# A change to a kernel

A Trainium2 kernel in Tile. Each change is traced through the code before it is run; then its result is given, and at the end why.

## The inputs

From the reference program:

~~~python
kernel_name = 'mk_conv_preact_d2_conv_nchw512_ad2af8'
~~~

The reference program's inputs, by name, type and shape:

~~~text
x: float32 [8, 512, 32, 32]
L0_conv_cv1_w: float32 [512, 512, 1, 1]
L0_conv_cv1_bn: float32 [4, 512]
L0_conv_cv2_w: float32 [512, 1024, 1, 1]
L0_conv_cv2_bn: float32 [4, 512]
L0_conv_m_cv1_w: float32 [2, 256, 256, 3, 3]
L0_conv_m_cv1_bn: float32 [2, 4, 256]
L0_conv_m_qkv_w: float32 [2, 768, 256, 1, 1]
L0_conv_m_rw: float32 [2, 1, 4, 64, 1, 32]
L0_conv_m_rh: float32 [2, 1, 4, 64, 32, 1]
L0_conv_m_cv2_w: float32 [2, 256, 256, 1, 1]
L0_conv_m_cv2_bn: float32 [2, 4, 256]
L1_conv_dw_w: float32 [512, 1, 3, 3]
L1_conv_dw_b: float32 [512]
L1_conv_bn1_g: float32 [512]
L1_conv_bn1_b: float32 [512]
L1_conv_bn1_m: float32 [512]
L1_conv_bn1_v: float32 [512]
L1_conv_pw_w: float32 [512, 512, 1, 1]
L1_conv_pw_b: float32 [512]
L1_conv_bn2_g: float32 [512]
L1_conv_bn2_b: float32 [512]
L1_conv_bn2_m: float32 [512]
L1_conv_bn2_v: float32 [512]
~~~

## The kernel

This version passes the check below. Parts that the changes do not touch are left out, as marked.

~~~python
from contextlib import ExitStack
import concourse.bass as bass
import concourse.tile as tile
from concourse import mybir
from concourse._compat import with_exitstack
from concourse.masks import make_identity
F32 = mybir.dt.float32
AF = mybir.ActivationFunctionType
ALU = mybir.AluOpType
AX = mybir.AxisListType
P = 128
B, C, F = 8, 512, 32
HW = F * F
KC = C // P
C2 = 256
HEADS, HD = 4, 64
GROUP = 16
NBN = 24
BN0, BN1, BN2, BN3, BN4, BN5 = 0, 4, 8, 12, 16, 20
V_BN, V_AB, V_DW, V_RW, V_RH = 0, 96, 104, 140, 268
V_N = 396
LIMIT = 1e20
PITCH = F // 4 + 1
NWORK = 11
NRING = 4
class InOrder:
    def __init__(self, tc, engine):
        self.tc, self.engine, self.last = tc, engine, None
    def __getattr__(self, name):
        method = getattr(self.engine, name)
        def call(*args, **kwargs):
            made = method(*args, **kwargs)
            if self.last is not None:
                how = mybir.DependencyInfo(
                    mybir.DependencyClass.NoSync, mybir.DependencyReason.DATA
                )
                self.tc.add_manual_dep(made.ins, self.last, how, reason="in_order")
            self.last = made.ins.name
            return made
        return call
class Engines:
    def __init__(self, tc):
        nc = tc.nc
        self.tensor, self.vector = InOrder(tc, nc.tensor), InOrder(tc, nc.vector)
        self.scalar, self.sync = InOrder(tc, nc.scalar), InOrder(tc, nc.sync)
        self.gpsimd = nc.gpsimd
@with_exitstack
def fast_kernel(
# ... lines 49 to 61 left out
):
    nc = Engines(tc)
    const = ctx.enter_context(tc.tile_pool(name="const", bufs=1))
    workp = ctx.enter_context(tc.tile_pool(name="work", bufs=NWORK))
    ringp = ctx.enter_context(tc.tile_pool(name="ring", bufs=NRING))
    dram = ctx.enter_context(tc.tile_pool(name="dram", bufs=1, space=bass.MemoryType.DRAM))
    small = ctx.enter_context(tc.tile_pool(name="small", bufs=4))
    ps_big = ctx.enter_context(tc.tile_pool(name="ps_big", bufs=2, space=bass.MemoryType.PSUM))
    ps_acc = ctx.enter_context(tc.tile_pool(name="ps_acc", bufs=3, space=bass.MemoryType.PSUM))
    ps_mm = ctx.enter_context(tc.tile_pool(name="ps_mm", bufs=1, space=bass.MemoryType.PSUM))
    def const_tile(shape, name):
        return const.tile(shape, F32, tag=name, name=name)
    def work_tile(name):
        return workp.tile([P, HW], F32, tag="work", name=name)
    def big_tile(name):
        return ps_big.tile([P, 2, 512], F32, tag="big", name=name)
    def bank_tile(name):
        return ps_acc.tile([P, 512], F32, tag="acc", name=name)
    pt = [const_tile([P, HW], f"pt{c}") for c in range(KC)]
    x_all = const_tile([P, KC, HW], "xt")
    xt = [x_all[:, c, :] for c in range(KC)]
    h_all = const_tile([P, KC, HW], "ht")
    ht = [h_all[:, c, :] for c in range(KC)]
    def load_chunk(dst, b, c):
        nc.sync.dma_start(dst[c], x[b, c * P : (c + 1) * P, :])
    def load(dst, b):
        for c in range(KC):
            load_chunk(dst, b, c)
# ... lines 90 to 93 left out
    nc.scalar.dma_start(g_sb, gmat)
    w1_sb = const_tile([P, KC, C], "w1_sb")
    nc.scalar.dma_start(w1_sb, w1)
    wm2_sb = const_tile([P, 2, 2, C2], "wm2_sb")
    wpw_sb = const_tile([P, KC, C], "wpw_sb")
    y0 = const_tile([P, 2, HW], "y0")
    yp = [const_tile([P, 4, 2, F, PITCH], f"yp{l}") for l in range(2)]
    z = const_tile([P, 2, HW], "z")
    qy = const_tile([P, 2, HW], "qy")
    kr = const_tile([P, 2, HW], "kr")
    vt = const_tile([P, HW // P, C2], "vt")
    u_dram = [
        [dram.tile([P, 2, 4, 2, P], F32, tag=f"u{l}_{i}", name=f"u{l}") for i in range(6)]
        for l in range(2)
    ]
    raw = [[t.rearrange("p a b -> p (a b)")[:, : 6 * C2] for t in (qy, kr, vt)]]
    spare = h_all.rearrange("p a b -> p (a b)")
    raw.append([spare[:, i * 6 * C2 : (i + 1) * 6 * C2] for i in range(2)])
    raw[1].append(x_all.rearrange("p a b -> p (a b)")[:, : 6 * C2])
    def load_raw(l, dy):
        nc.sync.dma_start(raw[l][dy], wm1[:, l, 3 * dy : 3 * dy + 3])
    for dy in range(3):
        load_raw(0, dy)
    ones = const_tile([P, 32], "ones")
    nc.gpsimd.memset(ones, 1.0)
    rng = const_tile([P, B * 2 * HEADS], "rng")
    rng_used = [0]
    mhalf = const_tile([P, NBN], "mhalf")
    nc.gpsimd.memset(mhalf, -0.5)
    for t in yp:
        nc.gpsimd.memset(t, 0.0)
    bn = v_sb[:, V_BN : V_BN + 4 * NBN].rearrange("p (f n) -> p f n", n=NBN)
    sc = const_tile([P, NBN], "sc")
    bi = const_tile([P, NBN], "bi")
    nc.vector.tensor_scalar(sc[:, :BN4], bn[:, 3, :BN4], 1e-3, None, ALU.add)
    nc.vector.tensor_scalar(sc[:, BN4:], bn[:, 3, BN4:], 1e-5, None, ALU.add)
    nc.gpsimd.tensor_tensor(sc, sc, mhalf, ALU.pow)
    nc.vector.tensor_tensor(sc, sc, bn[:, 0, :], ALU.mult)
    nc.vector.tensor_tensor(bi, bn[:, 2, :], sc, ALU.mult)
    nc.vector.tensor_tensor(bi, bn[:, 1, :], bi, ALU.subtract)
    ab = const_tile([P, 8], "ab")
    nc.vector.tensor_tensor(ab, v_sb[:, V_AB : V_AB + 8], sc[:, BN4:], ALU.mult)
    nc.vector.tensor_tensor(bi[:, BN4:], bi[:, BN4:], ab, ALU.add)
    sc12 = const_tile([P, 4], "sc12")
    nc.vector.tensor_scalar(sc12, sc[:, BN2 : BN2 + 4], -1.0 / 12.0, None, ALU.mult)
    dw = v_sb[:, V_DW : V_DW + 9 * KC].rearrange("p (c t) -> p c t", t=9)
    rw = v_sb[:, V_RW : V_RW + 4 * F].rearrange("p (l m w) -> p l m w", l=2, w=F)
    rh = v_sb[:, V_RH : V_RH + 4 * F].rearrange("p (l m h) -> p l m h", l=2, h=F)
    def act(o, i, func, n):
        nc.scalar.activation(o, i, func, bias=bi[:, n : n + 1], scale=sc[:, n : n + 1])
    def img(ap):
        return ap.rearrange("p (h w) -> p h w", w=F)
    def flat(ps):
        return ps.rearrange("p n f -> p (n f)")
    def by_phase(ap):
        return ap.rearrange("p (h t r) -> p r h t", t=F // 4, r=4)
    def phases(ap):
        return ap.rearrange("p (r h t) -> p r h t", h=F, t=F // 4)
    def rows(ap):
        return ap.rearrange("p (q t) -> p q t", t=F // 4)
    def inner(t, m):
        return t[:, :, m, :, : F // 4]
    def kc2(ap):
        return ap.rearrange("p (m c) -> p m c", m=2)
    def pump(bg, n=1):
        for _ in range(min(n, len(bg))):
            piece = bg.pop(0)
            if piece is None:
                return
            piece()
    def flush(bg):
        while bg:
            pump(bg, len(bg))
    PAIRS = ((1, 2), (3, 4), (0, 5))
    def transform_weights(l):
        tt, stt = nc.vector.tensor_tensor, nc.vector.scalar_tensor_tensor
        planes = {}
        def halves(t):
            return kc2(t[:, : 2 * C2]), kc2(t[:, 2 * C2 :])
        def along_rows(j, dy):
            g = [kc2(raw[l][dy][:, 2 * C2 * t : 2 * C2 * (t + 1)]) for t in range(3)]
            t = planes[j, dy] = work_tile("uplane")
            p, q = halves(t)
            if j == 2:
                nc.scalar.mul(p, g[0], 1.5)
                nc.scalar.mul(q, g[2], 6.0)
                return
            a, _ = halves(work_tile("wtmp"))
            if j == 0:
                tt(a, g[0], g[2], ALU.add)
                tt(p, a, g[1], ALU.add)
                tt(q, a, g[1], ALU.subtract)
            else:
                stt(a, g[2], 4.0, g[0], ALU.mult, ALU.add)
                stt(p, g[1], 2.0, a, ALU.mult, ALU.add)
                stt(q, g[1], -2.0, a, ALU.mult, ALU.add)
        def store(j, c, t):
            for m in range(2):
                src = t.rearrange("p (i m x) -> p i m x", i=2, m=2)[:, :, m]
                dst = u_dram[l][2 * j + m][:, :, c].rearrange("p i k o -> p i (k o)")
                nc.sync.dma_start(dst, src)
        def inner_rows(j):
            t = work_tile("ucomp")
            tt(t, planes[j, 0], planes[j, 2], ALU.add)
            u = work_tile("ucomp")
            tt(u, t, planes[j, 1], ALU.add)
            store(j, 1, u)
            tt(t, t, planes[j, 1], ALU.subtract)
            store(j, 2, t)
        def outer_rows(j):
            for c, dy in ((0, 0), (3, 2)):
                t = planes.pop((j, dy))
                nc.scalar.mul(t, t, 2.0)
                store(j, c, t)
        work = []
        for j in range(3):
            work += [lambda j=j, dy=dy: along_rows(j, dy) for dy in range(3)]
            work += [lambda j=j: inner_rows(j), lambda j=j: outer_rows(j)]
        return work
    def ring_sources():
        for b in range(B):
            for l in range(2):
                for i in range(6):
                    yield u_dram[l][i].rearrange("p a b c d -> p (a b c d)"), 2048
                yield wqkv[:, l].rearrange("p k o -> p (k o)"), 1536
            for m in range(KC):
                yield w2[:, :, m * P : (m + 1) * P], 1024
# ... lines 221 to 223 left out
    def ring_load(n=1):
        for _ in range(n):
            if len(sources) <= held[0]:
                held[1] += bool(held[0])
                continue
            src = sources.pop(0)
            t = ringp.tile([P, 2048], F32, tag="ring", name="wring")
            o = t[:, : src[1]]
            if src[1] == 1024:
                o = o.rearrange("p (k o) -> p k o", o=P)
            nc.sync.dma_start(o, src[0])
            ring.append(t)
    class Weights:
        def __enter__(self):
            return ring.pop(0)
        def __exit__(self, *_):
            ring_load()
    def group_norm(src, dst, chunks):
        n = len(chunks)
        mv = small.tile([P, n, 2], F32, tag=f"mv{n}", name="mv", bufs=2)
        gm, rs, nb = (
            small.tile([P, n], F32, tag=f"{t}{n}", name=t, bufs=2) for t in ("gm", "rs", "nb")
        )
        def stats(i, c):
            st = small.tile([P, 2, 6], F32, tag="st", name="st")
            for h in range(2):
                nc.vector.bn_stats(st[:, h, :], src[c][:, h * 512 : (h + 1) * 512])
            nc.vector.bn_aggr(mv[:, i, :], st)
        d = small.tile([P, n], F32, tag=f"d{n}", name="d", bufs=2)
        def means():
            pm = ps_mm.tile([P, 512], F32, tag="mm", name="pm")
            nc.tensor.matmul(pm[:, :n], g_sb, mv[:, :, 0], start=True, stop=True)
            nc.vector.tensor_copy(gm, pm[:, :n])
            nc.vector.tensor_tensor(d, mv[:, :, 0], gm, ALU.subtract)
            nc.vector.tensor_tensor(d, d, d, ALU.mult)
            nc.vector.tensor_tensor(d, d, mv[:, :, 1], ALU.add)
        def deviations():
            pv = ps_mm.tile([P, 512], F32, tag="mm", name="pv")
            nc.tensor.matmul(pv[:, :n], g_sb, d, start=True, stop=True)
            nc.vector.tensor_scalar(rs, pv[:, :n], 1e-5, None, ALU.add)
            nc.gpsimd.tensor_tensor(rs, rs, mhalf[:, :n], ALU.pow)
            nc.vector.scalar_tensor_tensor(nb, gm, -1.0, rs, ALU.mult, ALU.mult)
        def apply(i, c):
            nc.scalar.activation(
                dst(c), src[c], AF.Identity, bias=nb[:, i : i + 1], scale=rs[:, i : i + 1]
            )
        work = [lambda i=i, c=c: stats(i, c) for i, c in enumerate(chunks)]
        work += [means, deviations]
        work += [lambda i=i, c=c: apply(i, c) for i, c in enumerate(chunks)]
        return work
    def layer1_front():
        norm = {}
        def normed(c):
            norm[c] = work_tile("xn")
            return norm[c]
        gn = [group_norm(xt, normed, chunks) for chunks in ((0, 1), (2, 3))]
        def before(c):
            gn[c // 2][4 + c % 2]()
            nc.scalar.mul(ht[c], norm[c], dw[:, c, 4:5])
        def tap(c, t):
            dst, src = img(ht[c]), img(norm[c])
            dy, dx = t // 3 - 1, t % 3 - 1
            o = dst[:, max(0, -dy) : F - max(0, dy), max(0, -dx) : F - max(0, dx)]
            i = src[:, max(0, dy) : F - max(0, -dy), max(0, dx) : F - max(0, -dx)]
            nc.vector.scalar_tensor_tensor(o, i, dw[:, c, t : t + 1], o, ALU.mult, ALU.add)
        def relu(c):
            norm.pop(c)
            act(ht[c], ht[c], AF.Relu, BN4 + c)
        def prune(c):
            keep = small.tile([P, 1], F32, tag="keep", name="keep")
            nc.vector.tensor_reduce(keep, ht[c], AX.X, ALU.max)
            nc.vector.tensor_scalar(keep, keep, 4.0, None, ALU.is_ge)
            nc.gpsimd.tensor_scalar(ht[c], ht[c], keep, 1.0, ALU.mult, ALU.mult)
        taps = []
        for c in range(KC):
            taps += [lambda c=c, t=t: tap(c, t) for t in range(9) if t != 4]
            taps[-1] = lambda c=c, last=taps[-1]: (last(), relu(c))
            if c:
                taps.insert(9 * c, lambda c=c: prune(c - 1))
        taps.append(lambda: prune(KC - 1))
        return gn[0][:4], gn[1][:4], [lambda c=c: before(c) for c in range(KC)], taps
    def layer1_back(b):
        box = {}
        def half(m, n):
            ps = bank_tile("ps_pw")
            for k in range(KC):
                nc.tensor.matmul(
                    ps,
                    wpw_sb[:, k, m * P : (m + 1) * P],
                    ht[k][:, n * 512 : (n + 1) * 512],
                    start=(k == 0),
                    stop=(k == KC - 1),
                )
            if n == 0:
                box[m] = work_tile("pw")
            act(box[m][:, n * 512 : (n + 1) * 512], ps, AF.Relu, BN5 + m)
        def finish(m):
            w = box.pop(m)
            keep = small.tile([P, 1], F32, tag="keep2", name="keep2")
            nc.vector.tensor_reduce(keep, w, AX.X, ALU.max)
            nc.vector.tensor_scalar(keep, keep, 1e-3, None, ALU.is_ge)
            nc.vector.scalar_tensor_tensor(xt[m], w, keep, xt[m], ALU.mult, ALU.add)
            nc.sync.dma_start(out[b, m * P : (m + 1) * P, :], xt[m])
        halves = [lambda m=m, n=n: half(m, n) for m in range(KC) for n in range(2)]
        return halves, [lambda m=m: finish(m) for m in range(KC)]
    def cv1():
        open_ = {}
        def first(m, ks):
            if m not in open_:
                open_[m] = big_tile("ps_cv1")
            ps = open_[m]
            for k in ks:
                for n in range(2):
                    nc.tensor.matmul(
                        ps[:, n, :],
                        w1_sb[:, k, m * P : (m + 1) * P],
                        pt[k][:, n * 512 : (n + 1) * 512],
                        start=(k == 0),
                        stop=(k == KC - 1),
                    )
            if ks[-1] == KC - 1:
                act(inner(yp[0], m - 2), by_phase(flat(ps)), AF.Silu, BN0 + m)
        def half(m, n):
            ps = bank_tile("ps_y0")
            for k in range(KC):
                nc.tensor.matmul(
                    ps,
                    w1_sb[:, k, m * P : (m + 1) * P],
                    pt[k][:, n * 512 : (n + 1) * 512],
                    start=(k == 0),
                    stop=(k == KC - 1),
                )
            dst = phases(y0[:, m, :])[:, :, n * 16 : n * 16 + 16]
            act(dst, by_phase(ps), AF.Silu, BN0 + m)
        return (
            [lambda m=m, ks=ks: first(m, ks) for m in (2, 3) for ks in ((0, 1), (2, 3))],
            [lambda m=m, n=n: half(m, n) for m in range(2) for n in range(2)],
        )
    def conv3(l, fill, early, ends_work):
# ... lines 363 to 365 left out
        def tap(r, off):
            n = 2 * F * PITCH
            a = yf[:, r * n + off : (r + 1) * n + off]
            return a.rearrange("p (q t) -> p q t", t=PITCH)[:, :, :n8]
        d = [tap(3, -1), tap(0, 0), tap(1, 0), tap(2, 0), tap(3, 0), tap(0, 1)]
        keep = {}
        def temps():
            t = work_tile("vtmp")
            return rows(t[:, :512]), rows(t[:, 512:])
        comps = [t.rearrange("p a b -> p (a b)") for t in (kr, vt, qy)]
        def component(j, c):
            return comps[j][:, c * 512 : (c + 1) * 512]
        def along_rows(j):
# ... lines 379 to 392 left out
            else:
                c, e = keep.pop("ce")
                g, h = temps()
                tt(g, d[0], d[2], ALU.subtract)
# ... lines 397 to 400 left out
        def across_rows(j, pair):
            x = pair.rearrange("p (q i y t) -> p q i y t", q=4, y=2, t=n8)
            o = [component(j, c).rearrange("p (q i t) -> p q i t", q=4, t=n8) for c in range(4)]
            tt(o[1], x[:, :, :, 0], x[:, :, :, 1], ALU.add)
            tt(o[2], x[:, :, :, 1], x[:, :, :, 0], ALU.subtract)
            last = F // 2 - 1
            tt(o[0][:, :, 1:], x[:, :, :last, 1], x[:, :, 1:, 1], ALU.subtract)
            nc.scalar.mul(o[0][:, :, 0], x[:, :, 0, 1], -1.0)
            tt(o[3][:, :, :last], x[:, :, :last, 0], x[:, :, 1:, 0], ALU.subtract)
            nc.scalar.copy(o[3][:, :, last], x[:, :, last, 0])
        def products(j):
            ps = big_tile("ps_c3")
            place = {1: 0, 0: 1, 2: 2, 3: 3}
            with Weights() as wt:
                u = wt.rearrange("p (i c k o) -> p i c k o", i=2, c=4, k=2)
                for c in (1, 2, 0, 3):
                    for i in range(2):
                        at = place[c] * 256 + i * P
                        for k in range(2):
                            nc.tensor.matmul(
                                flat(ps)[:, at : at + P],
                                u[:, i, c, k, :],
                                component(j, c)[:, (2 * i + k) * P : (2 * i + k + 1) * P],
                                start=(k == 0),
                                stop=(k == 1),
                            )
            return [rows(flat(ps)[:, place[c] * 256 : (place[c] + 1) * 256]) for c in range(4)]
        def rows_back(ms, dst):
            c1 = rows(work_tile("c1")[:, :256])
            nc.scalar.copy(c1, ms[1])
            o = dst.rearrange("p (q y t) -> p q y t", y=2, t=n8)
            even, odd = o[:, :, 0], o[:, :, 1]
            tt(even, ms[2], c1, ALU.add)
            tt(odd, c1, ms[2], ALU.subtract)
            tt(even, ms[0], even, ALU.add)
            tt(odd, odd, ms[3], ALU.subtract)
        inner_planes = [work_tile("mid") for _ in range(2)]
        outer_planes = [work_tile("mid") for _ in range(2)]
        ys = []
        def along_back(m):
            ab = inner_planes[m].rearrange("p (j i n) -> p j i n", j=2, i=2)
            sd, y = work_tile("sd"), work_tile("y")
            tt(sd[:, :512].rearrange("p (j n) -> p j n", j=2), ab[:, :, 0], ab[:, :, 1], ALU.add)
            tt(
                sd[:, 512:].rearrange("p (j n) -> p j n", j=2),
                ab[:, :, 0],
                ab[:, :, 1],
                ALU.subtract,
            )
            su, uu, dd, vv = (sd[:, i * 256 : (i + 1) * 256] for i in range(4))
            y4 = y.rearrange("p (r n) -> p r n", r=4)
            stt(y4[:, 0], uu, -0.25, su, ALU.mult, ALU.add)
            stt(y4[:, 3], vv, -2.0, dd, ALU.mult, ALU.add)
            stt(y4[:, 1], vv, -0.5, dd, ALU.mult, ALU.add)
            tt(y4[:, 2], su, uu, ALU.subtract)
            ys.append(y)
        def close(m, ms):
            pc = outer_planes[m][:, :512]
            rows_back(ms, pc)
            ends = ys[m].rearrange("p (r n) -> p r n", r=4)[:, 0:4:3]
            tt(ends, ends, pc.rearrange("p (r n) -> p r n", r=2), ALU.subtract)
            n = 2 * l + m
            nc.scalar.activation(
                z[:, m, :],
                ys[m],
                AF.Silu,
                bias=bi[:, BN2 + n : BN2 + n + 1],
                scale=sc12[:, n : n + 1],
            )
        across_rows(0, along_rows(0))
        pump(fill, early)
        across_rows(1, along_rows(1))
        pair = along_rows(2)
        rows_back(products(0), inner_planes[0][:, :512])
        across_rows(2, pair)
        rows_back(products(0), inner_planes[1][:, :512])
        rows_back(products(1), inner_planes[0][:, 512:])
        along_back(0)
        rows_back(products(1), inner_planes[1][:, 512:])
        pump(ends_work)
        along_back(1)
        ms = products(2)
        pump(ends_work)
        close(0, ms)
        ms = products(2)
        flush(fill)
        close(1, ms)
        flush(ends_work)
    def qkv(l, bg, counts):
        counts = list(counts)
        with Weights() as wt:
            w = wt[:, : 6 * C2].rearrange("p (k o) -> p k o", k=2)
            def products(ms):
                tiles = [big_tile("ps_qk") for _ in ms]
                for k in range(2):
                    for m, ps in zip(ms, tiles):
                        for n in range(2):
                            nc.tensor.matmul(
                                ps[:, n, :],
                                w[:, k, m * P : (m + 1) * P],
                                z[:, k, n * 512 : (n + 1) * 512],
                                start=(k == 0),
                                stop=(k == 1),
                            )
                return tiles
            pump(bg, counts.pop(0))
            for m, ps in enumerate(products((2, 3))):
                kk = phases(kr[:, m, :])
                full = [P, 4, F, F // 4]
                col = rw[:, l, m, :].rearrange("p (t r) -> p r t", r=4)
                row = rh[:, l, m, :].unsqueeze(1).unsqueeze(3)
                nc.vector.tensor_tensor(
                    kk, phases(flat(ps)), col.unsqueeze(2).to_broadcast(full), ALU.add
                )
                nc.gpsimd.tensor_tensor(kk, kk, row.to_broadcast(full), ALU.add)
                pump(bg, counts.pop(0))
            for g in range(2):
                ps = ps_big.tile([P, 4, C2], F32, tag="big", name="ps_v")
                for j in range(4):
                    jt = 4 * g + j
                    for k in range(2):
                        nc.tensor.matmul(
                            ps[:, j, :],
                            z[:, k, jt * P : (jt + 1) * P],
                            w[:, k, 2 * C2 : 3 * C2],
                            start=(k == 0),
                            stop=(k == 1),
                        )
                nc.scalar.copy(vt[:, 4 * g : 4 * g + 4, :], ps)
                pump(bg, counts.pop(0))
            for m in range(2):
                (ps,) = products((m,))
                nc.scalar.copy(qy[:, m, :], flat(ps))
                pump(bg, counts.pop(0))
    def attention(bg, when, tail):
        last = HW // P - 1
        steps = [(m, ih, jt) for m in range(2) for ih in range(2) for jt in range(HW // P)]
        es, sm, accs, rs = {}, {}, {}, {}
        quarters = [(r, c) for c in range(2) for r in range(2)]
        def half(r):
            return slice(r * HD, (r + 1) * HD)
        def scores(s):
            m, ih, jt = steps[s]
            ps = big_tile("ps_s")
            for a, c in quarters:
                j = jt * P + c * HD
                nc.tensor.matmul(
                    ps[half(c), a, :],
                    kr[half(a), m, j : j + HD],
                    qy[half(a), m, ih * 512 : (ih + 1) * 512],
                    start=True,
                    stop=True,
                )
            e = work_tile("e").rearrange("p (a n) -> p a n", a=2)
            nc.scalar.activation(flat(e), flat(ps), AF.Exp, scale=HD ** -0.5)
            es[s] = e
            if jt == 1:
                sm[m, ih] = work_tile("sum").rearrange("p (a n) -> p a n", a=2)
                nc.vector.tensor_tensor(flat(sm[m, ih]), flat(es[s - 1]), flat(e), ALU.add)
            elif jt:
                t = flat(sm[m, ih])
                nc.vector.tensor_tensor(t, t, flat(e), ALU.add)
        def values(s):
            m, ih, jt = steps[s]
            if jt == 0:
                accs[m, ih] = [bank_tile(f"ps_av{r}") for r in range(2)]
            e = es.pop(s)
            for r, a in quarters:
                h = 2 * m + a
                nc.tensor.matmul(
                    accs[m, ih][r][half(a), :],
                    vt[half(r), jt, h * HD : (h + 1) * HD],
                    e[half(r), a, :],
                    start=(jt == 0),
                    stop=(jt == last),
                )
            if jt == last:
                lo, hi = accs.pop((m, ih))
                part = work_tile("part")[:, :512]
                nc.scalar.copy(part, hi)
                zz = z[:, m, ih * 512 : (ih + 1) * 512]
                nc.vector.tensor_tensor(zz, lo, part, ALU.add)
        def sums(m):
            dn = ps_mm.tile([P, 512], F32, tag="mm", name="ps_dn")
            for i in range(4):
                t = sm[m, i // 2]
                nc.tensor.matmul(
                    dn[32 * i : 32 * (i + 1), :], ones, t[:, i % 2, :], start=True, stop=True
                )
            n = rng_used[0]
            rng_used[0] += 2
            r = work_tile("r")
            nc.scalar.activation(r[:, 512:], dn, AF.Copy, accum_out=rng[:, n : n + 1])
            def part(q):
                c = slice(q * 128, (q + 1) * 128)
                nc.vector.reciprocal(r[:, c], dn[:, c])
            def spread():
                wide = rs[m] = work_tile("rw")
                for i in range(4):
                    for h in range(2):
                        at = (i % 2) * HD + 32 * h
                        nc.scalar.dma_start(
                            wide[at : at + 32, (i // 2) * 512 : (i // 2 + 1) * 512],
                            r[32 * i : 32 * (i + 1), :512],
                        )
            def check():
                nc.scalar.activation(
                    r[:, 512:], r[:, :512], AF.Copy, accum_out=rng[:, n + 1 : n + 2]
                )
            return [lambda q=q: part(q) for q in range(4)], spread, check
        def scale(m):
            nc.vector.tensor_tensor(z[:, m, :], z[:, m, :], rs.pop(m), ALU.mult)
        for s in range(len(steps) + 2):
            if s < len(steps):
                scores(s)
            if s >= 2:
                values(s - 2)
            if s == 19:
                parts, spread, check = sums(0)
            if 20 <= s < 24:
                parts[s - 20]()
            if s == 25:
                spread()
                check()
            if s == 29:
                scale(0)
            if s in when:
                pump(bg)
        flush(bg)
        tail[0]()
        parts, spread, check = sums(1)
        for part in parts:
            part()
        spread()
        tail[1]()
        scale(1)
        check()
    def cv2m(l):
        for n in range(2):
            for m in range(2):
                ps = bank_tile("ps_m2")
                for k in range(2):
                    nc.tensor.matmul(
                        ps,
                        wm2_sb[:, l, k, m * P : (m + 1) * P],
                        z[:, k, n * 512 : (n + 1) * 512],
                        start=(k == 0),
                        stop=(k == 1),
                    )
                t = work_tile("m2")[:, :512]
                act(t, ps, AF.Silu, BN3 + 2 * l + m)
                r = slice(2 * n, 2 * n + 2)
                dst = inner(yp[1], m) if l == 0 else phases(qy[:, m, :])
                nc.vector.tensor_tensor(dst[:, r], phases(t), inner(yp[l], m)[:, r], ALU.add)
    def cv2():
        open_ = {}
        def rhs(k, n):
            i, m = k // 2, k % 2
            if i in (1, 2):
                return yp[i - 1][:, 2 * n : 2 * n + 2, m, :, : F // 4]
            return (y0 if i == 0 else qy)[:, m, n * 512 : (n + 1) * 512]
        def products(m, ks):
            if m not in open_:
                open_[m] = big_tile("ps_cv2"), ring.pop(0)
            ps, wt = open_[m]
            w = wt[:, : 2 * KC * P].rearrange("p (k o) -> p k o", o=P)
            for k in ks:
                for n in range(2):
                    nc.tensor.matmul(
                        ps[:, n, :],
                        w[:, k, :],
                        rhs(k, n),
                        start=(k == 0),
                        stop=(k == 2 * KC - 1),
                    )
        def finish(m):
            ps, _ = open_.pop(m)
            ring_load()
            t = work_tile("c2")
            act(by_phase(t), phases(flat(ps)), AF.Silu, BN1 + m)
            nc.vector.tensor_tensor(xt[m], t, xt[m], ALU.add)
        return products, finish
    gn = group_norm(pt, lambda c: pt[c], range(KC))
    flush(gn)
    flush(transform_weights(0))
    ring_load(NRING)
    nc.sync.dma_start(wm2_sb, wm2)
    nc.sync.dma_start(wpw_sb, wpw)
    QUIET = (5, 8, 11, 14, 17, 18, 24, 26, 27, 28, 30, 31, 32, 33)
    halves, finishes, taps, before, late = [], [], [], [], []
    for b in range(B):
        first, y0_work = cv1()
        pump(first)
        pump(taps, 2)
        pump(late)
        pump(first)
        pump(taps, 2)
        pump(late)
        pump(before)
        pump(first)
        pump(taps, 2)
        pump(before)
        pump(first)
        pump(taps, 3)
        pump(y0_work, 2)
        conv3(0, y0_work, 1, [])
        if b == 0:
            for dy in range(3):
                load_raw(1, dy)
            taps = transform_weights(1)
        elif b + 1 < B:
            load(pt, b + 1)
        qkv(0, taps, (4, 2, 2, 2, 2, 2, 2))
        attention(taps, QUIET, (lambda: pump(halves), lambda: pump(halves, 2)))
        pump(finishes)
        if b == 0:
            held[0] = 0
            ring_load(held[1])
            load(pt, b + 1)
        cv2m(0)
        pump(halves, 2)
        conv3(1, halves, 1, finishes)
        load(xt, b)
        stats = group_norm(pt, lambda c: pt[c], range(KC)) if b + 1 < B else []
        qkv(1, [], (0,) * 7)
        products, finish = cv2()
        attention(
            stats[:KC],
            (6, 10, 14, 17),
            (lambda: products(0, (0, 1)), lambda: (products(0, (2, 3, 4, 5)), products(1, (0,)))),
        )
        stats = stats[KC:]
        cv2m(1)
        early, late, before, taps = layer1_front()
        products(1, (1, 2, 3))
        pump(stats)
        products(1, (4, 5))
        pump(stats)
        products(0, (6, 7))
        finish(0)
        pump(early)
        products(1, (6, 7))
        finish(1)
        pump(early)
        pump(stats, 2)
        products(2, (0, 1, 2))
        pump(early)
        pump(stats, 2)
        products(2, (3, 4))
        pump(early)
        products(2, (5, 6, 7))
        pump(before)
        finish(2)
        pump(taps, 3)
        pump(late)
        products(3, (0, 1, 2, 3))
        pump(taps, 3)
        pump(before)
        products(3, (4, 5, 6, 7))
        pump(taps, 4)
        finish(3)
        pump(late)
        halves, finishes = layer1_back(b)
    flush(late)
    flush(before)
    flush(taps)
    while halves:
        pump(halves, 2)
        pump(finishes)
    nc.vector.tensor_scalar(rng, rng, LIMIT, None, ALU.is_lt)
    oks = small.tile([P, 1], F32, tag="oks", name="oks", bufs=1)
    nc.vector.tensor_reduce(oks, rng, AX.X, ALU.min)
    pk = ps_mm.tile([P, 512], F32, tag="mm", name="pk")
    nc.tensor.matmul(pk[:1, :1], oks, ones[:, :1], start=True, stop=True)
    nc.vector.tensor_scalar(flag, pk[:1, :1], P - 0.5, None, ALU.is_lt)
@with_exitstack
def general_kernel(
    ctx: ExitStack,
    tc: tile.TileContext,
    x: bass.AP,
    vecs: bass.AP,
    gmat: bass.AP,
    w1: bass.AP,
    wm1: bass.AP,
    wqkv: bass.AP,
    wm2: bass.AP,
    w2: bass.AP,
    wpw: bass.AP,
    out: bass.AP,
):
    nc = tc.nc
    const = ctx.enter_context(tc.tile_pool(name="g_const", bufs=1))
    epool = ctx.enter_context(tc.tile_pool(name="g_epool", bufs=2))
    accp = ctx.enter_context(tc.tile_pool(name="g_accp", bufs=1))
    small = ctx.enter_context(tc.tile_pool(name="g_small", bufs=4))
    ps_big = ctx.enter_context(tc.tile_pool(name="gps_big", bufs=2, space=bass.MemoryType.PSUM))
    ps_t = ctx.enter_context(tc.tile_pool(name="gps_t", bufs=2, space=bass.MemoryType.PSUM))
    ps_mm = ctx.enter_context(tc.tile_pool(name="gps_mm", bufs=2, space=bass.MemoryType.PSUM))
    def const_tile(shape, name):
        return const.tile(shape, F32, tag=name, name=name)
    pt = [const_tile([P, HW], f"pt{c}") for c in range(KC)]
    xt = [const_tile([P, HW], f"xt{c}") for c in range(KC)]
    def load(dst, b):
        for c in range(KC):
            nc.sync.dma_start(dst[c], x[bass.ds(b, 1), c * P : (c + 1) * P, :].rearrange("o c n -> (o c) n"))
    v_sb = const_tile([P, V_N], "v_sb")
    nc.scalar.dma_start(v_sb, vecs)
# ... lines 808 to 817 left out
    nc.scalar.dma_start(wqkv_sb, wqkv)
    nc.sync.dma_start(wm2_sb, wm2)
    nc.sync.dma_start(wm1_sb[:, 1], wm1[:, 1])
    nc.sync.dma_start(w2_sb, w2)
    nc.sync.dma_start(wpw_sb, wpw)
    ident = const_tile([P, P], "ident")
    make_identity(nc, ident)
    mhalf = const_tile([P, NBN], "mhalf")
    nc.gpsimd.memset(mhalf, -0.5)
    y0 = const_tile([P, 2, HW], "y0")
    yp = [const_tile([P, 2, F + 2, F + 2], f"yp{l}") for l in range(2)]
    for t in yp:
        nc.gpsimd.memset(t, 0.0)
    z = const_tile([P, 2, HW], "z")
    qy = const_tile([P, 2, HW], "qy")
    kr = const_tile([P, 2, HW], "kr")
    vt = const_tile([P, HW // P, C2], "vt")
    at = [const_tile([P, 4, 512], f"at{i}") for i in range(2)]
    bn = v_sb[:, V_BN : V_BN + 4 * NBN].rearrange("p (f n) -> p f n", n=NBN)
    sc = const_tile([P, NBN], "sc")
    bi = const_tile([P, NBN], "bi")
    nc.vector.tensor_scalar(sc[:, :BN4], bn[:, 3, :BN4], 1e-3, None, ALU.add)
    nc.vector.tensor_scalar(sc[:, BN4:], bn[:, 3, BN4:], 1e-5, None, ALU.add)
    nc.gpsimd.tensor_tensor(sc, sc, mhalf, ALU.pow)
    nc.vector.tensor_tensor(sc, sc, bn[:, 0, :], ALU.mult)
    nc.vector.tensor_tensor(bi, bn[:, 2, :], sc, ALU.mult)
# ... lines 844 to 849 left out
    rh = v_sb[:, V_RH : V_RH + 4 * F].rearrange("p (l m h) -> p l m h", l=2, h=F)
    def act(o, i, func, n):
        nc.scalar.activation(o, i, func, bias=bi[:, n : n + 1], scale=sc[:, n : n + 1])
    def img(ap):
        return ap.rearrange("p (h w) -> p h w", w=F)
    def flat(ps):
        return ps.rearrange("p n f -> p (n f)")
    def inner(t, m):
        return t[:, m, 1 : F + 1, 1 : F + 1]
    def group_norm(src, dst):
        mv = small.tile([P, KC, 2], F32, tag="mv", name="mv", bufs=2)
        gm = small.tile([P, KC], F32, tag="gm", name="gm", bufs=2)
        rs = small.tile([P, KC], F32, tag="rs", name="rs", bufs=2)
        def stats(c):
            st = small.tile([P, 2, 6], F32, tag="st", name="st")
            for n in range(2):
                nc.vector.bn_stats(st[:, n, :], src[c][:, n * 512 : (n + 1) * 512])
            nc.vector.bn_aggr(mv[:, c, :], st)
        def groups():
            pm = ps_mm.tile([P, 512], F32, tag="mm", name="pm")
            nc.tensor.matmul(pm[:, :KC], g_sb, mv[:, :, 0], start=True, stop=True)
            nc.vector.tensor_copy(gm, pm[:, :KC])
            d = small.tile([P, KC], F32, tag="d", name="d", bufs=2)
            nc.vector.tensor_tensor(d, mv[:, :, 0], gm, ALU.subtract)
            nc.vector.tensor_tensor(d, d, d, ALU.mult)
            nc.vector.tensor_tensor(d, d, mv[:, :, 1], ALU.add)
            pv = ps_mm.tile([P, 512], F32, tag="mm", name="pv")
            nc.tensor.matmul(pv[:, :KC], g_sb, d, start=True, stop=True)
            nc.vector.tensor_scalar(rs, pv[:, :KC], 1e-5, None, ALU.add)
            nc.gpsimd.tensor_tensor(rs, rs, mhalf[:, :KC], ALU.pow)
        def apply(c):
            nc.vector.tensor_scalar(
                dst[c], src[c], gm[:, c : c + 1], rs[:, c : c + 1], ALU.subtract, ALU.mult
            )
        work = [lambda c=c: stats(c) for c in range(KC)]
        work.append(groups)
        work += [lambda c=c: apply(c) for c in range(KC)]
        return work
    def layer1_front():
        work = group_norm(xt, pt)
        for c in range(KC):
            src = img(pt[c])
            acc = accp.tile([P, HW], F32, tag="acc", name="acc")
            dst = img(acc)
            def tap(t, c=c, src=src, dst=dst):
                dy, dx = t // 3 - 1, t % 3 - 1
                o = dst[:, max(0, -dy) : F - max(0, dy), max(0, -dx) : F - max(0, dx)]
                i = src[:, max(0, dy) : F - max(0, -dy), max(0, dx) : F - max(0, -dx)]
                nc.vector.scalar_tensor_tensor(o, i, dw[:, c, t : t + 1], o, ALU.mult, ALU.add)
            def first(c=c, acc=acc):
                nc.vector.tensor_scalar(acc, pt[c], dw[:, c, 4:5], None, ALU.mult)
            def last(c=c, acc=acc):
                act(pt[c], acc, AF.Relu, BN4 + c)
                keep = small.tile([P, 1], F32, tag="keep", name="keep")
                nc.vector.tensor_reduce(keep, pt[c], AX.X, ALU.max)
                nc.vector.tensor_scalar(keep, keep, 4.0, None, ALU.is_ge)
                nc.gpsimd.tensor_scalar(pt[c], pt[c], keep, 1.0, ALU.mult, ALU.mult)
            work.append(first)
            work += [lambda t=t, tap=tap: tap(t) for t in range(9) if t != 4]
            work.append(last)
        return work
    def layer1_back(b):
        for m in range(KC):
            ps = ps_big.tile([P, 2, 512], F32, tag="big", name="gps_pw")
            for k in range(KC):
                for n in range(2):
                    nc.tensor.matmul(
                        ps[:, n, :],
                        wpw_sb[:, k, m * P : (m + 1) * P],
                        pt[k][:, n * 512 : (n + 1) * 512],
                        start=(k == 0),
                        stop=(k == KC - 1),
                    )
            act(flat(ps), flat(ps), AF.Relu, BN5 + m)
            keep = small.tile([P, 1], F32, tag="keep2", name="keep2")
            nc.vector.tensor_reduce(keep, flat(ps), AX.X, ALU.max)
            nc.vector.tensor_scalar(keep, keep, 1e-3, None, ALU.is_ge)
            nc.vector.scalar_tensor_tensor(xt[m], flat(ps), keep, xt[m], ALU.mult, ALU.add)
            nc.sync.dma_start(out[bass.ds(b, 1), m * P : (m + 1) * P, :].rearrange("o c n -> (o c) n"), xt[m])
    def cv1():
        for m in (2, 3, 0, 1):
            ps = ps_big.tile([P, 2, 512], F32, tag="big", name="gps_cv1")
            for k in range(KC):
                for n in range(2):
                    nc.tensor.matmul(
                        ps[:, n, :],
                        w1_sb[:, k, m * P : (m + 1) * P],
                        pt[k][:, n * 512 : (n + 1) * 512],
                        start=(k == 0),
                        stop=(k == KC - 1),
                    )
            if m < 2:
                act(y0[:, m, :], flat(ps), AF.Silu, BN0 + m)
            else:
                act(inner(yp[0], m - 2), img(flat(ps)), AF.Silu, BN0 + m)
    def conv3(l):
        src = yp[l]
        for m in range(2):
            ps = ps_big.tile([P, 2, 512], F32, tag="big", name="gps_c3")
            for i in range(18):
                t, k = i // 2, i % 2
                dy, dx = t // 3, t % 3
                for n in range(2):
                    nc.tensor.matmul(
                        ps[:, n, :],
                        wm1_sb[:, l, t, m, k, :],
                        src[:, k, dy + 16 * n : dy + 16 * n + 16, dx : dx + F],
                        start=(i == 0),
                        stop=(i == 17),
                    )
            act(z[:, m, :], flat(ps), AF.Silu, BN2 + 2 * l + m)
    def qkv(l):
        for m in range(4):
            ps = ps_big.tile([P, 2, 512], F32, tag="big", name="gps_qk")
            for k in range(2):
                for n in range(2):
                    nc.tensor.matmul(
                        ps[:, n, :],
                        wqkv_sb[:, l, k, m * P : (m + 1) * P],
                        z[:, k, n * 512 : (n + 1) * 512],
                        start=(k == 0),
                        stop=(k == 1),
                    )
            if m < 2:
                nc.scalar.activation(qy[:, m, :], flat(ps), AF.Copy, scale=HD ** -0.5)
            else:
                kk = img(kr[:, m - 2, :])
                nc.vector.tensor_tensor(
                    kk,
                    img(flat(ps)),
                    rw[:, l, m - 2, :].unsqueeze(1).to_broadcast([P, F, F]),
                    ALU.add,
                )
                nc.gpsimd.tensor_tensor(
                    kk, kk, rh[:, l, m - 2, :].unsqueeze(2).to_broadcast([P, F, F]), ALU.add
                )
        for g in range(2):
            ps = ps_big.tile([P, 4, C2], F32, tag="big", name="gps_v")
            for j in range(4):
                jt = 4 * g + j
                for k in range(2):
                    nc.tensor.matmul(
                        ps[:, j, :],
                        z[:, k, jt * P : (jt + 1) * P],
                        wqkv_sb[:, l, k, 2 * C2 : 3 * C2],
                        start=(k == 0),
                        stop=(k == 1),
                    )
            nc.scalar.copy(vt[:, 4 * g : 4 * g + 4, :], ps)
    def attention(work):
# ... lines 1000 to 1003 left out
        def scores(s):
            h, ib, it = steps[s]
            r0, m, i0 = (h % 2) * HD, h // 2, ib * 512 + it * P
            ps = ps_big.tile([P, 2, 512], F32, tag="big", name="gps_s")
            for n in range(2):
                nc.tensor.matmul(
                    ps[:, n, :],
                    qy[r0 : r0 + HD, m, i0 : i0 + P],
                    kr[r0 : r0 + HD, m, n * 512 : (n + 1) * 512],
                    start=True,
                    stop=True,
                )
            nmax = small.tile([P, 1], F32, tag="nmax", name="nmax")
            nc.vector.tensor_reduce(nmax, flat(ps), AX.X, ALU.max, negate=True)
            e = epool.tile([P, HW], F32, tag="e", name="e")
            den = small.tile([P, 1], F32, tag="den", name="den")
            nc.scalar.activation(e, flat(ps), AF.Exp, bias=nmax, accum_out=den)
            nc.vector.reciprocal(den, den)
            nc.gpsimd.tensor_scalar(e, e, den, 1.0, ALU.mult, ALU.mult)
            probs[s] = e
        def transposes(s):
            it = steps[s][2]
            e = probs.pop(s)
            for half in range(2):
                pt_ = ps_t.tile([P, 4, P], F32, tag="t", name="gps_tr")
                for j in range(4):
                    jt = 4 * half + j
                    nc.tensor.transpose(pt_[:, j, :], e[:, jt * P : (jt + 1) * P], ident)
                dst = at[half][:, :, it * P : (it + 1) * P]
                if half == 0:
                    nc.vector.tensor_copy(dst, pt_)
                else:
                    nc.scalar.copy(dst, pt_)
        def values(s):
            h, ib, _ = steps[s]
            r0, m = (h % 2) * HD, h // 2
            pv = ps_mm.tile([P, 512], F32, tag="mm", name="gps_av")
            for jt in range(8):
                nc.tensor.matmul(
                    pv[r0 : r0 + HD, :],
                    vt[:, jt, h * HD : (h + 1) * HD],
                    at[jt // 4][:, jt % 4, :],
# ... lines 1046 to 1060 left out
    def cv2m(l):
        for m in range(2):
            ps = ps_big.tile([P, 2, 512], F32, tag="big", name="gps_m2")
            for k in range(2):
                for n in range(2):
                    nc.tensor.matmul(
                        ps[:, n, :],
                        wm2_sb[:, l, k, m * P : (m + 1) * P],
                        z[:, k, n * 512 : (n + 1) * 512],
                        start=(k == 0),
                        stop=(k == 1),
                    )
            act(flat(ps), flat(ps), AF.Silu, BN3 + 2 * l + m)
            dst = inner(yp[1], m) if l == 0 else img(qy[:, m, :])
            nc.vector.tensor_tensor(dst, img(flat(ps)), inner(yp[l], m), ALU.add)
    def cv2():
        def rhs(k, n):
            i, m = k // 2, k % 2
            if i in (1, 2):
                return yp[i - 1][:, m, 1 + 16 * n : 17 + 16 * n, 1 : F + 1]
            return (y0 if i == 0 else qy)[:, m, n * 512 : (n + 1) * 512]
        for m in range(KC):
            ps = ps_big.tile([P, 2, 512], F32, tag="big", name="gps_cv2")
            for k in range(2 * KC):
                for n in range(2):
                    nc.tensor.matmul(
                        ps[:, n, :],
                        w2_sb[:, k, m * P : (m + 1) * P],
                        rhs(k, n),
                        start=(k == 0),
                        stop=(k == 2 * KC - 1),
                    )
            act(flat(ps), flat(ps), AF.Silu, BN1 + m)
            nc.vector.tensor_tensor(xt[m], flat(ps), xt[m], ALU.add)
# ... lines 1095 to 1109 left out
def conv_stack_kernel(tc, *args):
    nc = tc.nc
    with tc.tile_pool(name="flagp", bufs=1) as flagp:
        flag = flagp.tile([1, 1], mybir.dt.int32, tag="flag", name="flag")
        fast_kernel(tc, flag, *args)
        again = nc.values_load(flag[0:1, 0:1], min_val=0, max_val=1)
        with tc.If(again > 0):
            general_kernel(tc, *args)
def kernel(**inputs):
# ... lines 1119 to 1124 left out
    def chunks(v):
        v = v.reshape(v.shape[:-1] + (-1, P))
        return np.moveaxis(v, -1, 0)
    def by_input(w):
        w = np.swapaxes(w, -1, -2)
        w = w.reshape(w.shape[:-2] + (-1, P, w.shape[-1]))
        return np.ascontiguousarray(np.moveaxis(w, -2, 0))
    def cols(v):
        return v.reshape(P, -1)
# ... lines 1134 to 1164 left out
    for name, v in arrays.items():
        maps[f"in_{name}"] = v
        args.append(nc.dram_tensor(f"in_{name}", v.shape, F32, kind="ExternalInput").ap())
    args.append(nc.dram_tensor("out_0", (B, C, HW), F32, kind="ExternalOutput").ap())
# ... lines 1169 to 1173 left out
~~~

## The check

Each version is built for the chip and then run in the instruction-level simulator with its race detector on. The run must end, and the outputs must be finite and agree with the reference within bounds. A version can fail by a data race, a semaphore race, a deadlock, NaN or inf, wrong values, a read of memory that it has not written, or a refusal by the build. The simulator fills memory that was never written with NaN and refuses most reads of bytes that still belong to an earlier tile. Tile gives a tile its slot at its first write; tiles of one tag take their slots in the order in which the code first writes them, while other ready work may be reordered; a deadlock over slots is found when the kernel is built.

## Change 1, to the kernel above

~~~diff
--- before.py
+++ after.py
@@ -118,6 +118,8 @@
     nc.gpsimd.memset(ones, 1.0)
     rng = const_tile([P, B * 2 * HEADS], "rng")
     rng_used = [0]
+    warm = const_tile([P, 2], "warm")
+    nc.gpsimd.memset(warm, 0.0)
     mhalf = const_tile([P, NBN], "mhalf")
     nc.gpsimd.memset(mhalf, -0.5)
     for t in yp:
@@ -479,12 +481,10 @@
         rows_back(products(1), inner_planes[1][:, 512:])
         pump(ends_work)
         along_back(1)
-        ms = products(2)
-        pump(ends_work)
-        close(0, ms)
-        ms = products(2)
+        close(0, products(2))
+        close(1, products(2))
+        nc.scalar.activation(warm[:, 1:], warm[:, :1], AF.Exp)
         flush(fill)
-        close(1, ms)
         flush(ends_work)
     def qkv(l, bg, counts):
         counts = list(counts)
@@ -597,19 +597,18 @@
             def spread():
                 wide = rs[m] = work_tile("rw")
                 for i in range(4):
-                    for h in range(2):
-                        at = (i % 2) * HD + 32 * h
-                        nc.scalar.dma_start(
-                            wide[at : at + 32, (i // 2) * 512 : (i // 2 + 1) * 512],
-                            r[32 * i : 32 * (i + 1), :512],
-                        )
+                    row = r[32 * i : 32 * i + 1, :512].unsqueeze(1).to_broadcast([1, HD, 512])
+                    nc.sync.dma_start(
+                        wide[half(i % 2), (i // 2) * 512 : (i // 2 + 1) * 512], row
+                    )
             def check():
                 nc.scalar.activation(
                     r[:, 512:], r[:, :512], AF.Copy, accum_out=rng[:, n + 1 : n + 2]
                 )
             return [lambda q=q: part(q) for q in range(4)], spread, check
-        def scale(m):
-            nc.vector.tensor_tensor(z[:, m, :], z[:, m, :], rs.pop(m), ALU.mult)
+        def scale(m, ih):
+            c = slice(ih * 512, (ih + 1) * 512)
+            nc.vector.tensor_tensor(z[:, m, c], z[:, m, c], rs[m][:, c], ALU.mult)
         for s in range(len(steps) + 2):
             if s < len(steps):
                 scores(s)
@@ -622,18 +621,18 @@
             if s == 25:
                 spread()
                 check()
-            if s == 29:
-                scale(0)
+            if s in (29, 30):
+                scale(0, s - 29)
             if s in when:
                 pump(bg)
         flush(bg)
-        tail[0]()
         parts, spread, check = sums(1)
         for part in parts:
             part()
         spread()
-        tail[1]()
-        scale(1)
+        tail()
+        scale(1, 0)
+        scale(1, 1)
         check()
     def cv2m(l):
         for n in range(2):
@@ -677,8 +676,10 @@
             ps, _ = open_.pop(m)
             ring_load()
             t = work_tile("c2")
-            act(by_phase(t), phases(flat(ps)), AF.Silu, BN1 + m)
-            nc.vector.tensor_tensor(xt[m], t, xt[m], ALU.add)
+            act(t, flat(ps), AF.Silu, BN1 + m)
+            o = xt[m].rearrange("p (h t r) -> p h t r", t=F // 4, r=4)
+            i = t.rearrange("p (r h t) -> p h t r", h=F, t=F // 4)
+            nc.vector.tensor_tensor(o, i, o, ALU.add)
         return products, finish
     gn = group_norm(pt, lambda c: pt[c], range(KC))
     flush(gn)
@@ -692,16 +693,16 @@
         first, y0_work = cv1()
         pump(first)
         pump(taps, 2)
-        pump(late)
         pump(first)
         pump(taps, 2)
+        pump(first)
+        pump(late)
+        pump(taps, 2)
+        pump(first)
         pump(late)
         pump(before)
-        pump(first)
         pump(taps, 2)
         pump(before)
-        pump(first)
-        pump(taps, 3)
         pump(y0_work, 2)
         conv3(0, y0_work, 1, [])
         if b == 0:
@@ -710,29 +711,25 @@
             taps = transform_weights(1)
         elif b + 1 < B:
             load(pt, b + 1)
-        qkv(0, taps, (4, 2, 2, 2, 2, 2, 2))
-        attention(taps, QUIET, (lambda: pump(halves), lambda: pump(halves, 2)))
+        qkv(0, taps, (4, 0, 3, 2, 2, 2, 0))
+        attention(taps, QUIET, lambda: pump(halves, 3))
         pump(finishes)
         if b == 0:
             held[0] = 0
             ring_load(held[1])
             load(pt, b + 1)
         cv2m(0)
-        pump(halves, 2)
+        pump(halves)
         conv3(1, halves, 1, finishes)
         load(xt, b)
         stats = group_norm(pt, lambda c: pt[c], range(KC)) if b + 1 < B else []
         qkv(1, [], (0,) * 7)
         products, finish = cv2()
-        attention(
-            stats[:KC],
-            (6, 10, 14, 17),
-            (lambda: products(0, (0, 1)), lambda: (products(0, (2, 3, 4, 5)), products(1, (0,)))),
-        )
+        attention(stats[:KC], (6, 10, 14, 17), lambda: products(0, range(6)))
         stats = stats[KC:]
         cv2m(1)
         early, late, before, taps = layer1_front()
-        products(1, (1, 2, 3))
+        products(1, (0, 1, 2, 3))
         pump(stats)
         products(1, (4, 5))
         pump(stats)
@@ -744,22 +741,23 @@
         pump(early)
         pump(stats, 2)
         products(2, (0, 1, 2))
-        pump(early)
         pump(stats, 2)
         products(2, (3, 4))
         pump(early)
         products(2, (5, 6, 7))
+        pump(early)
+        finish(2)
+        pump(late)
         pump(before)
-        finish(2)
         pump(taps, 3)
-        pump(late)
         products(3, (0, 1, 2, 3))
         pump(taps, 3)
         pump(before)
         products(3, (4, 5, 6, 7))
-        pump(taps, 4)
+        pump(taps)
         finish(3)
         pump(late)
+        pump(taps, 2)
         halves, finishes = layer1_back(b)
     flush(late)
     flush(before)
~~~

### Trace

1. The diff, hunk by hunk.
   - `warm`, a [P, 2] const tile, and a gpsimd memset of it.
   - The end of `conv3`: both `close` calls run back to back, one `pump(ends_work)` is dropped, a scalar Exp on `warm` is added, and `flush(fill)` moves behind `close(1, …)`.
   - `spread`: four sync DMAs with a broadcast source row replace eight scalar DMAs. `scale` takes `(m, ih)` and no longer pops `rs`.
   - The attention loop and tail: two `scale(0, …)` calls at s = 29 and 30, one `tail()` after `spread()`.
   - cv2 `finish`: `act` writes `t` in phase order, and the add permutes.
   - The pump order in cv1, the `qkv` counts, the halves counts, the `products` lists, and the pumps at the end of the b loop.

2. `warm`: is it written before it is read, and does it fit? `nc.gpsimd.memset(warm, 0.0)` covers both columns, and the Exp reads column 0 and writes column 1. Exp without a bias already occurs in `scores`. exp(0) = 1 is finite and nothing reads it. Repeated writes stay on one engine's in-order chain.
   Space per partition: pt, x_all and h_all 49152; w1 8192; wm2 4096; wpw 8192; y0, z, qy, kr, vt 40960; yp 18432; v_sb 1584 and g_sb 512, taking the latter as [P, P]; work 11 × 4096 = 45056; ring 4 × 8192 = 32768. That is 208944.
   The small consts are about 740 and the small pool about 1180, giving roughly 210870 of about 212,800. `warm` adds 8 bytes, or 32 if padded, which leaves about 2 KiB.

3. `spread`: do the new bytes equal the old? In `sums`, `ones` is [P, 32], so rows 32i..32i+31 of `dn` all hold the same column sum, and `r` has the reciprocal in each. Copying row 32i to 64 partitions therefore gives what two 32-row copies gave.
   Destinations: i=0 rows 0-63, columns 0-511; i=1 rows 64-127, the same columns; i=2 and i=3 columns 512-1023. `wide` is fully covered, and head i%2 and image half i//2 match `sm[m, i // 2]` and `t[:, i % 2, :]`.

4. Is that DMA legal? The source is [1, 64, 512] and the destination [64, 512], 32768 elements each, with different ranks. The kernel already has `nc.sync.dma_start(raw[l][dy], wm1[:, l, 3 * dy : 3 * dy + 3])`. There the destination is [P, 1536], while the source has a separate dimension of 3, so unequal ranks with equal counts are accepted there.
   The source's partition comes from dim 0 (count 1), dim 1 has step 0, and no later dim steps a partition. The Trainium skill's DMA page forbids naming a destination element twice but allows a repeating source; here only the source repeats.

5. Can moving `spread` to sync close a cycle? Sync keeps program order. Ahead of it stand, among others, the ring load from the `qkv` exit where one is made (its slot is freed by qkv's matmuls), `load(xt, b)` or `load(pt, b + 1)`, and at b = 0 the weight stores. All depend on work traced earlier. The DMAs wait on `reciprocal`, also earlier, and `scale` waits on the tracked writes of `wide`. Every edge points backwards.

6. `scale` without pop: `rs` is local to each `attention` call and `rs[m]` is set in `spread` at s = 25, before s = 29. z[:, 0, 0:512] is written by `values(7)` at s = 9 and the second half by `values(15)` at s = 17. Each half is scaled exactly once, for m = 1 as well, before `cv2m`.

7. `finish`: is the permutation right? `rhs` delivers columns as (r h t), with r pairs 2n, 2n+1. `act(t, flat(ps))` fills all 1024 columns in that order. `i` reads t as p h t r with strides 8, 1, 256, and `o` views xt[m] as (h t r), the same index order. Partition plus three free dims, all operands in SBUF from partition 0: the sum matches the old form.

8. Halves and finishes for b ≥ 1. `flush(bg)` ends the taps first. The tail then runs (0,0), (0,1), (1,0), and `pump(finishes)` runs finish(0), with box[0] complete. `pump(halves)` gives (1,1), and conv3's early pump gives (2,0). The single `pump(ends_work)` is finish(1), with box[1] complete.
   `flush(fill)` runs (2,1), (3,0), (3,1), and then finish(2) and finish(3) follow. `box` always holds what is popped, and `load(xt, b)` comes after. In conv3(0), the fourth y0 half still precedes `load(pt, b + 1)`.

9. Front part: does any tap run before its `before`? The taps list has c1's first tap at index 8, prune(0) at 9, c2's first at 17, c3's first at 26, 36 entries in all.
   End of b: early's four entries run after finish(0), after finish(1), and twice around products(2), so deviations precedes before(0). finish(2) precedes stats(2). Taps 3 + 3 run indices 0-5, before(1), then tap 6, finish(3), stats(3), taps 7 and 8. Index 8 needs before(1), which is done.
   Next b: taps 9-12, late means, 13-14, late deviations, before(2), 15-16 (the last one runs relu(1)), before(3). Index 17 comes only in `qkv`. After its 4+0+3+2+2+2+0 = 13 pumps, 30 entries are done, and QUIET's s = 5, 8, 11, 14, 17, 18 take the last six. After the last b, late, before and taps are flushed in that order, so dependencies hold there too.

10. Does anything exceed 11 work slots? At b = 0 the 13 pumps leave two of the 15 weight pieces for attention. Three `uplane` tiles are live at s = 5, with three `e`, one sum and two `ucomp`: 9.
    For b ≥ 1, xn3 lives to s = 17 beside three `e`, two sums and `part`: 7. In the ends of conv3: two y, two mid, c1, pw2, pw3: 7. The tail holds sums, r, rw, pw0, pw1 and part, also below 11. Stores for u_dram[1] are still traced before `held[0] = 0`, because `flush(bg)` precedes it.

11. PSUM. `close(0, products(2))` then `close(1, …)` holds one big tile at a time. `products(0, range(6))` opens one of two big slots, and `products(1, …)` the other after cv2m, whose own tiles are `acc`. Its k = 0..5 reads y0, yp[0] and yp[1] only, while qy (k = 6, 7) is read after `cv2m(1)`. k = 0 comes first for m = 1 now too, so `start` still opens its group.

12. Parts of along_rows, attention, conv3, kernel and values are marked as left out; no changed line rests on them. The riskiest new access is the broadcast DMA from one row of `r`, closed by the equal 32-row blocks of `dn` and by the `load_raw` precedent for unequal ranks. No fault was found, and the forecast is that it passes.

Verdict before the run: it passes the check (chance of passing: 90 in 100).

### Result

The version passed the check. It also gave the right result on a Trainium2 chip.

## Why change 1 passed

A near version produced NaN or inf:

~~~text
NonfiniteError: dt.float32@warm_125_set:[[1, 128], [1, 1]]_acted has 128 nonfinite elements, 100%
~~~

From that version to this one:

~~~diff
--- before.py
+++ after.py
@@ -119,5 +119,5 @@
     rng = const_tile([P, B * 2 * HEADS], "rng")
     rng_used = [0]
-    warm = const_tile([P, 1], "warm")
+    warm = const_tile([P, 2], "warm")
     nc.gpsimd.memset(warm, 0.0)
     mhalf = const_tile([P, NBN], "mhalf")
@@ -484,5 +484,5 @@
         close(0, products(2))
         close(1, products(2))
-        nc.scalar.activation(warm, warm, AF.Exp)
+        nc.scalar.activation(warm[:, 1:], warm[:, :1], AF.Exp)
         flush(fill)
         flush(ends_work)
~~~

The easiest place to break is the added `nc.scalar.activation(warm[:, 1:], warm[:, :1], AF.Exp)`, because it runs once per `conv3` call: two calls for each of B = 8 images, 16 in all, on a constant tile that is set only once by `nc.gpsimd.memset(warm, 0.0)`. It reads column 0 and writes column 1, so every call computes exp(0) = 1, and no printed line reads column 1.

The near version had `warm = const_tile([P, 1], "warm")` and `nc.scalar.activation(warm, warm, AF.Exp)`, where each call's input is the previous call's output. From 0 the values run 1, about 2.72, about 15.2, about 3.8e6, and the fifth call overflows fp32 to inf, the third image's first `conv3`. The message agrees: `warm` "has 128 nonfinite elements, 100%", which is P = 128 partitions of the one column. The message names no call, so the fifth is arithmetic, not a reading of the run.

The deciding rule comes from the code and the message: the check stops on a nonfinite activation result even in a tile no output uses. The broadcast `spread` and the moved pumps also hold, by the bounds in the trace.

The trace in hindsight. The forecast was right. Step 2 decided it: the Exp "reads column 0 and writes column 1", so the value stays 1 over all 16 calls. Step 10 is false at "xn3 lives to s = 17 beside three `e`, two sums and `part`: 7": `scores(17)` has jt = 1 and creates sm[1, 0] while sm[0, 0] and sm[0, 1] still wait for `sums(0)` at s = 19, so there are three sums and 8 tiles, still under NWORK = 11. The space total, tap indices, `qkv` pump total of 13 and `spread` destinations recount as stated. The result settles that the broadcast DMA with unequal ranks is accepted and that the tiles fit; it does not show how much space remains.

To carry over. When a dummy activation is added to a routine that is called repeatedly, check whether its output feeds its own next input and iterate the function over every call. The check rejects inf in an activation's result even in a tile that no output uses.
